# A change to a kernel

A Trainium2 kernel in raw Bass. Each change is traced through the code before it is run; then its result is given, and at the end why.

## The inputs

The reference program's inputs, by name, type and shape:

~~~text
x: float32 [16, 100, 256]
ctx_768: float32 [16, 361, 192]
mask_BxS2_bf1: bool [16, 361]
L0_attn_Wqkv: float32 [768, 256]
L0_attn_bqkv: float32 [768]
L0_attn_Wr: float32 [257, 16]
L0_attn_br: float32 [257]
L0_xattn_W_Q: float32 [256, 256]
L0_xattn_W_K: float32 [192, 256]
L0_xattn_W_V: float32 [192, 256]
L0_xattn_W_O: float32 [256, 256]
L0_xattn_ln_lat_g: float32 [256]
L0_xattn_ln_lat_b: float32 [256]
L0_xattn_ln_in_g: float32 [192]
L0_xattn_ln_in_b: float32 [192]
L0_ffn_U1: float32 [256, 64]
L0_ffn_V1: float32 [64, 1024]
L0_ffn_b1: float32 [1024]
L0_ffn_U2: float32 [1024, 64]
L0_ffn_V2: float32 [64, 256]
L0_ffn_b2: float32 [256]
L1_attn_qkv_w: float32 [768, 256]
L1_attn_qkv_b: float32 [768]
L1_attn_out_w: float32 [256, 256]
L1_attn_out_b: float32 [256]
L1_xattn_Wq: float32 [256, 256]
L1_xattn_Wk: float32 [192, 256]
L1_xattn_Wv: float32 [192, 256]
L1_xattn_Wo: float32 [256, 256]
L1_ffn_router_w: float32 [8, 256]
L1_ffn_router_b: float32 [8]
L1_ffn_w_up: float32 [8, 512, 256]
L1_ffn_w_down: float32 [8, 256, 512]
L1_ffn_shared_w_up: float32 [1, 512, 256]
L1_ffn_shared_w_down: float32 [1, 256, 512]
~~~

## The kernel

This version passes the check below. Parts that the changes do not touch are left out, as marked.

~~~python
from contextlib import ExitStack
import concourse.bass as bass
from concourse import mybir
from concourse.alu_op_type import AluOpType as ALU
ACT = mybir.ActivationFunctionType
AX = mybir.AxisListType.X
F32, BF16, U8 = mybir.dt.float32, mybir.dt.bfloat16, mybir.dt.uint8
F32R = mybir.dt.float32r
B, T, D = 16, 100, 256
S, DC = 361, 192
G = 4
GT = G * T
C = D // 128
CK = DC // 2
JT = [(0, 128), (128, 128), (256, S - 256)]
FF, RANK = 1024, 64
E, F = 8, 512
NE = E + 1
FC = F // 128
NR = 257
# ... lines 21 to 24 left out
PIECES = [0, 0, 1, 0, 2, 1]
WPIECES = [0, 1, 0, 2, 0, 1]
NSTACK = 16 * len(PIECES)
WSLOTS = 3
LAG = 3
# ... lines 30 to 39 stand in the diff
def nth(ring, phase, i):
    before = 0
    for name, uses in USES[ring].items():
        if name == phase:
            assert i < uses, (ring, phase, i)
            return before + i + 1
        before += uses
    raise KeyError(phase)
# ... lines 48 to 76 left out
class Self:
    heads, scale, hgs, keys, tiles, lead = 16, 0.25, 4, T, [(0, T)], 2
    def __init__(self, phase, relative, steps, last, then):
        self.p, self.relative, self.steps, self.last, self.then = phase, relative, steps, last, then
class Cross:
    keys, tiles, relative, last = S, JT, False, {}
    def __init__(self, phase, pre, heads, scale, masked, lead, steps):
        self.p, self.pre, self.heads, self.scale, self.masked = phase, pre, heads, scale, masked
        self.hgs, self.lead, self.steps = heads // 4, lead, steps
CROSS1 = Cross("C1", "P1", 8, float(32 ** -0.5), False, 1, C1_STEPS)
CROSS4 = Cross("C4", "P4", 16, 0.25, True, 2, C4_STEPS)
SELF0, SELF3 = Self("S0", True, S0_STEPS, S0_LAST, CROSS1), Self("S3", False, S3_STEPS, S3_LAST, CROSS4)
# ... lines 89 to 105 left out
def decoder(nc, a, out):
    with ExitStack() as ctx:
        def sb(name, shape, dt=F32):
            return ctx.enter_context(nc.sbuf_tensor(name, shape, dt))
# ... lines 110 to 113 left out
        def sem(name):
            return ctx.enter_context(nc.semaphore(name))
# ... lines 116 to 126 left out
        u2, v2 = sb("u2", [128, FF // 128, 128]), sb("v2", [128, D])
        b1c, one64 = sb("b1c", [128, FF // 128]), sb("one64", [128, 1])
        rw, rb = sb("rw", [128, C, E]), sb("rb", [T, E])
        rank8 = sb("rank8", [T, E])
        sele = sb("sele", [128, E, 128])
        ident = sb("ident", [128, 128])
        identb = sb("identb", [128, 128], BF16)
        mask16, mask32 = sb("mask16", [128, 8]), sb("mask32", [128, 4])
        negones = sb("negones", [T, 128], BF16)
        ones32 = sb("ones32", [128, 32])
        neghalf = sb("neghalf", [128, 4])
        alibi = sb("alibi", [T, 16, T], BF16)
# ... lines 139 to 154 left out
        oT = sb("oT", [128, 4, T])
        rec = sb("rec", [T, 16])
# ... lines 157 to 163 stand in the diff
        UNION = 51200
        union, union_r = sb_both("union", [128, UNION // 4])
# ... lines 166 to 183 left out
        vx = region(8672, 128, [2, 3, 512], F32)
        cT = region(20960, CK, [2, 2, S], F32)
        cx = region(26736, 128, [2, 3, DC], F32)
# ... lines 187 to 190 left out
        qtok = region(1600, 128, [GT], F32)
# ... lines 192 to 202 left out
        qp_dram = nc.dram_tensor("q_pieces", (3, D, GT), BF16).ap()
        banks = {r: [ctx.enter_context(nc.psum_tensor(f"{r}_{i}", [128, 512], F32)) for i in range(n)]
                 for r, n in DEPTH.items()}
        def bank(ring, n):
            return banks[ring][(n - 1) % DEPTH[ring]]
# ... lines 208 to 213 stand in the diff
            group_sems.append(s)
            return s
# ... lines 216 to 222 stand in the diff
        half_in = [gsem(f"half_in{i}") for i in range(2 * WSLOTS)]
        down_used = gsem("down_used")
        half_hi, half_lo = gsem("half_hi"), gsem("half_lo")
        x_hi, x_lo = gsem("x_hi"), gsem("x_lo")
        hid_hi_made = gsem("hid_hi_made")
        hid_lo_made = gsem("hid_lo_made")
        pieces_made = gsem("pieces_made")
        kTb_made = gsem("kTb_made")
        qbdb_made = gsem("qbdb_made")
        qbd_made = gsem("qbd_made")
        dshift_made = gsem("dshift_made")
        var_made = gsem("var_made")
        rstd_made = gsem("rstd_made")
        ln_done = gsem("ln_done")
        z_made = gsem("z_made")
        cz_made = gsem("cz_made")
        bias_made = gsem("bias_made")
# ... lines 240 to 254 stand in the diff
        s0_fills = [("content", 0), ("content", 1), ("content", 2), ("rows", 0), ("rows", 1)]
        for u in range(4 * G):
            s0_fills += [("content", u + 3)] if u + 3 < 4 * G else []
            s0_fills += [("rows", u + 2)] if u + 2 < 4 * G else []
        def pa_content(b, hg):
            return nth("pa", "S0", 7 + s0_fills.index(("content", 4 * b + hg)))
# ... lines 261 to 269 left out
        def wait_half_used(engine, k):
# ... lines 271 to 273 left out
            else:
                engine.wait_ge(full["pb"], nth("pb", "M5", e * FC + FC - 1))
        def half_parts(k):
            return wh_slots[k // 2 % WSLOTS][:, k % 2, :], experts_r[:, k // 2 % WSLOTS, k % 2 * 1024:(k % 2 + 1) * 1024]
        def kv_fill(L, b, ring, i):
            per = USES[ring][L.pre]
            if b == 0:
                return nth(ring, L.pre, i)
            return nth(ring, L.p, (2 if ring == "pk0" else 0) + (b - 1) * per + i)
# ... lines 283 to 298 stand in the diff
                for t, n in ((u1, "u1"), (v1, "v1"), (u2, "u2"), (v2, "v2"), (b1c, "b1c")):
                    act.dma_start(t[:], a[n]).then_inc(w_ffn, 16)
                act.dma_start(wqkv[3][:], a["wqkv3"]).then_inc(w_self3, 16)
                act.dma_start(bqk[3][:], a["bqk3"]).then_inc(w_self3, 16)
# ... lines 303 to 308 stand in the diff
                act.dma_start(colmask[0:S - 256, 2, :], a["maskT"][256:S, :]).then_inc(w_cross4, 16)
                act.dma_start(rowmask[:], a["mask"].rearrange("b s -> (b s)").partition_broadcast(T)).then_inc(w_cross4, 16)
# ... lines 311 to 314 left out
            def _(dve):
                nc.vector.memset(negones[:], -1.0).then_inc(made, 1)
                nc.vector.memset(ones32[:], 1.0).then_inc(made, 1)
# ... lines 318 to 324 stand in the diff
                pick = union[0:R, 300:303]
                hb = union[0:R, 400:400 + 130].bitcast(BF16)[:, 0:NR]
                mb = union[0:R, 600:600 + 130].bitcast(BF16)[:, 0:NR]
                lb = union[0:R, 800:800 + 130].bitcast(BF16)[:, 0:NR]
                r = union[0:R, 1000:1000 + NR]
# ... lines 330 to 340 left out
                nc.vector.tensor_scalar(r, hb, pick[:, 0:1], None, ALU.mult).then_inc(made, 1)
                dve.wait_ge(made, 12)
                nc.vector.scalar_tensor_tensor(out=r2, in0=mb, scalar=pick[:, 1:2], in1=r, op0=ALU.mult, op1=ALU.add).then_inc(made, 1)
                dve.wait_ge(made, 13)
                nc.vector.scalar_tensor_tensor(out=wstack[:], in0=lb, scalar=pick[:, 2:3], in1=r2, op0=ALU.mult, op1=ALU.add).then_inc(made, 1)
                dve.wait_ge(made, 14)
        with nc.Fori(0, B // G, 1) as g:
# ... lines 348 to 354 stand in the diff
                    sync.dma_start(qp_dram.rearrange("s (c p) t -> p s c t", p=128), pieces[:]).then_inc(pieces_out, 16)
                    sync.wait_ge(pieces_out, 16)
                    for s, piece in enumerate(PIECES):
                        sync.dma_start(qstack[16 * s:16 * s + 16], qp_dram[piece].rearrange("(h d) t -> d h t", d=16)).then_inc(qstack_in, 16)
                    for b in range(G):
                        if b < 2:
                            sync.wait_ge(full["pa"], nth("pa", "S0", 6))
                        else:
                            sync.wait_ge(full["pk1"], kv_fill(CROSS1, b - 2, "pk1", 0))
                            sync.wait_ge(full["pk0"], kv_fill(CROSS1, b - 2, "pk0", 0))
# ... lines 365 to 370 stand in the diff
                        src = a["ctxT"][bass.ds(g * G + b, 1)].rearrange("a d s -> (a d) s")
                        sync.dma_start(cT[:, b % 2, :, :], src.rearrange("(k p) s -> p k s", p=CK)).then_inc(cT_in[b % 2], 16)
                    for k in range(2 * WSLOTS, 2 * NE):
                        wait_half_used(sync, k - 2 * WSLOTS)
                        sync.dma_start(half(k), a["experts"][k // 2][:, k % 2 * 1024:(k % 2 + 1) * 1024]).then_inc(half_in[k % (2 * WSLOTS)], 16)
# ... lines 376 to 382 stand in the diff
                    def claim(ring, n):
                        if n > DEPTH[ring]:
                            pe.wait_ge(done[ring], n - DEPTH[ring])
                        return bank(ring, n)
                    def transpose_x(ph, src, ready, counts):
                        for b in range(G):
                            pe.wait_ge(ready, counts[b])
                            for c, ring in enumerate(("pk0", "pk1")):
                                n = nth(ring, ph, 0)
                                p = claim(ring, n) if b == 0 else bank(ring, n)
                                last = nc.tensor.transpose(p[:, b * T:(b + 1) * T], src[:, b, c * 128:(c + 1) * 128], ident[0:T, 0:T])
                                if b == G - 1:
                                    last.then_inc(full[ring], 1)
                    def wait_xT(ph):
                        pe.wait_ge(done["pk0"], nth("pk0", ph, 0))
                        pe.wait_ge(done["pk1"], nth("pk1", ph, 0))
# ... lines 399 to 411 left out
                    def positions():
                        pe.wait_ge(qstack_in, 16 * len(PIECES))
                        pe.wait_ge(pool_step, 1)
                        for k in range(13):
                            ring = "pa" if k % 2 == 0 else "pb"
# ... lines 417 to 448 left out
                    def values(L, b, i):
                        wv_l = wv[1] if L is CROSS1 else wv[4]
                        n = kv_fill(L, b, "pk1", (1 if L is CROSS1 else 0) + i)
                        p = claim("pk1", n)
                        j0, J = JT[i]
# ... lines 454 to 459 stand in the diff
                           start=True, stop=True).then_inc(full["pa"], 1)
                    def rows(L, b, hg):
                        s = b % 2
                        if L.relative:
                            pe.wait_ge(done["pa"], pa_content(b, hg))
                            p = claim("pa", pa_max(L, b, hg))
                            for h in range(4):
                                last = nc.tensor.transpose(p[0:T, h * T:(h + 1) * T], s0[:, s, 4 * hg + h, :], ident[0:T, 0:T])
# ... lines 468 to 474 stand in the diff
                            h = 4 * hg + u
                            last = mm(p[:, u * T:(u + 1) * T], qbdb[:, s, h * T:h * T + 128], kTb[:, h // 8, b * T:(b + 1) * T],
                                      start=False, stop=True, skip_group_check=True)
# ... lines 478 to 484 stand in the diff
                        s, d = b % 2, hg_of(L, b, hg)
                        if not L.relative:
                            pe.wait_ge(qbd_made, QBD[L.p] + b + 1)
                        j0, J = L.tiles[j]
                        p = claim("pb", pb_exp(L, b, hg, j))[0:J, 0:4 * T]
# ... lines 490 to 499 left out
                        mm(p, negones[:, 0:J], dshift[:, d % 4, :], start=False, stop=True).then_inc(full["pb"], 1)
# ... lines 501 to 528 left out
                    def epilogue(L, li, b, part):
                        per = 1 if L.relative else 3
# ... lines 531 to 567 left out
                    def attention(L, li):
# ... lines 569 to 586 left out
                        times_v(L, G - 1, L.hgs - 1)
                        for part in range(3):
# ... lines 589 to 599 stand in the diff
                    pe.wait_ge(w_cross1, 96)
                    attention(SELF0, 0)
                    transpose_x("X1", z, z_made, [b + 1 for b in range(G)])
                    wait_xT("X1")
# ... lines 604 to 610 left out
                    pe.wait_ge(done["pk0"], nth("pk0", "F2", 0))
                    NF = FF // 128
                    n_po = nth("po", "F2", 0)
                    for i in range(NF + LAG):
                        if i < NF:
                            n = nth("pb", "F2", i)
                            mm(claim("pb", n)[:, 0:GT], v1[:, i * 128:(i + 1) * 128], ptok, start=True, stop=True).then_inc(full["pb"], 1)
                        if i >= LAG:
                            f = i - LAG
                            if f == 0:
                                claim("po", n_po)
                            pe.wait_ge(done["pb"], nth("pb", "F2", f))
                            last = mm(bank("po", 1)[:, 0:GT], u2[:, f, :], hid[:, f, :], start=(f == 0), stop=(f == NF - 1))
# ... lines 624 to 632 stand in the diff
                    attention(SELF3, 3)
                    transpose_x("X4", x, ln_done, [LN["S3"] + b + 1 for b in range(G)])
                    wait_xT("X4")
                    for i in range(C):
                        project_T("pk0", nth("pk0", "C4", i), wq[4], 128 * i)
# ... lines 638 to 650 left out
                    for i in range(chunks + LAG):
# ... lines 652 to 661 left out
                        if i >= LAG:
# ... lines 663 to 669 left out
                            for k, (w, hs) in enumerate(steps):
                                for c in range(C):
                                    last = mm(yb[c][:, 0:GT], w[:, c * 128:(c + 1) * 128], hs, start=(u == 0 and k == 0), stop=(u == chunks - 1 and k == 2))
                                    if u == chunks - 1 and k == 2:
                                        last.then_inc(full["pa"], 1)
                            if f == FC - 1 and e + WSLOTS < NE:
                                last.then_inc(down_used, 1)
                        if i == FC:
# ... lines 678 to 682 left out
                            pe.wait_ge(done["pk0"], nth("pk0", "M5", 0))
                        if i % FC == 0 and 0 < i < chunks:
# ... lines 685 to 688 left out
                                pe.wait_ge(done["pk1"], nth("pk1", "X5", 0))
                            mm(bank("pk1", 1)[:, 0:GT], sele[:, e, :], ctop, start=True, stop=True).then_inc(full["pk1"], 1)
# ... lines 691 to 700 stand in the diff
                    def copy_xT(ph):
                        n = nth("pk0", ph, 0)
                        act.wait_ge(full["pk0"], n)
                        fn(xT[:, 0, :], bank("pk0", n)[:, 0:GT], ACT.Copy).then_inc(done["pk0"], 1)
                    def project_q(L):
                        for c in range(C):
                            n = nth("pk0", L.p, c)
                            act.wait_ge(full["pk0"], n)
                            fn(qT[:, c, :], bank("pk0", n)[:, 0:GT], ACT.Copy).then_inc(done["pk0"], 1)
                    def self_project(li, L):
                        for i in range(4):
                            n = nth("pk0", L.p, i)
                            act.wait_ge(full["pk0"], n)
                            dst = (qT if i < C else kT)[:, i % C, :]
                            fn(dst, bank("pk0", n)[:, 0:GT], ACT.Identity, bias=bqk[li][:, i:i + 1]).then_inc(done["pk0"], 1)
# ... lines 716 to 725 left out
                    def attention(L):
                        for u in range(G * L.hgs):
# ... lines 728 to 731 left out
                            for j, (j0, J) in enumerate(L.tiles):
                                n = pb_exp(L, b, hg, j)
                                act.wait_ge(full["pb"], n)
                                src, dst = bank("pb", n)[0:J, 0:4 * T], pT[0:J, d % 3, j, :]
# ... lines 736 to 758 left out
                    for k in range(1, 13, 2):
                        n = nth("pb", "S0", k // 2)
                        act.wait_ge(full["pb"], n)
                        fn(pos[:, :, 8 * k:8 * k + 8], bank("pb", n)[0:T, :].rearrange("p (i m) -> p m i", i=8), ACT.Copy).then_inc(done["pb"], 1)
# ... lines 763 to 766 left out
                    fn(xT[:, 0, :], bank("pk0", n)[:, 0:GT], ACT.Identity, bias=lat_gb[:, 2:3], scale=lat_gb[:, 0:1]).then_inc(done["pk0"], 1)
# ... lines 768 to 773 left out
                    fn(ptok, bank("pk0", n)[:, 0:GT], ACT.Copy).then_inc(done["pk0"], 1)
                    for i in range(FF // 128):
                        n = nth("pb", "F2", i)
                        act.wait_ge(full["pb"], n)
                        fn(hid[:, i, :], bank("pb", n)[:, 0:GT], ACT.Gelu_apprx_tanh, bias=b1c[:, i:i + 1]).then_inc(done["pb"], 1)
# ... lines 779 to 785 stand in the diff
                    project_q(CROSS4)
                    attention(CROSS4)
# ... lines 788 to 792 left out
                    for i in range(NE * FC + 1):
                        if i < NE * FC:
                            if i == FC + 1:
                                n = nth("pk0", "M5", 0)
                                act.wait_ge(full["pk0"], n)
                                fn(ctop[0:E, :], bank("pk0", n)[0:E, 0:GT], ACT.Copy).then_inc(done["pk0"], 1)
                            n = nth("pb", "M5", i)
                            act.wait_ge(full["pb"], n)
                            fn(hid[:, i % 4, :], bank("pb", n)[:, 0:GT], ACT.Silu).then_inc(done["pb"], 1)
# ... lines 802 to 812 left out
                def _(pool):
                    steps = [0]
                    def block_diagonal(L, b):
                        per = L.heads // C
                        m = mask16 if per == 8 else mask32
                        for c in range(C):
                            dst = qbd[:, b % 2, c * per * T:(c + 1) * per * T].rearrange("p (h t) -> p h t", h=per)
                            q = qT[:, c, b * T:(b + 1) * T].unsqueeze(1).broadcast_to([128, per, T])
                            ins = nc.gpsimd.tensor_tensor(dst, q, m[:].unsqueeze(2).broadcast_to([128, per, T]), ALU.mult)
                        ins.then_inc(qbd_made, 1)
                    def diagonal_shifts(L, b, hg):
# ... lines 824 to 828 left out
                        dst = dshift[:, d % 4, :].rearrange("p (h t) -> p h t", h=4)
# ... lines 830 to 837 left out
                    def inverse_std(what, b):
                        r = ASK[(what, b)]
                        P, n = (128, 3) if what == "cx" else (T, 1)
                        pool.wait_ge(var_made, r + 1)
                        nc.gpsimd.tensor_scalar(vare[0:P, r % 4, 0:n], mv[0:P, r % 4, 0:n, 1], EPS, None, ALU.add).then_inc(pool_step, 1)
                        steps[0] += 1
                        pool.wait_ge(pool_step, steps[0])
                        nc.gpsimd.tensor_tensor(rstd[0:P, r % 4, 0:n], vare[0:P, r % 4, 0:n], neghalf[0:P, 0:n], ALU.pow).then_inc(rstd_made, 1)
                    def attention(L):
                        ph = L.p
                        pool.wait_ge(done["pk0"], nth("pk0", ph, C - 1))
                        block_diagonal(L, 0)
                        for hg in range(L.lead):
                            diagonal_shifts(L, 0, hg)
                        if L.relative:
# ... lines 853 to 858 stand in the diff
                                inverse_std(ph, b - 1)
                            if u + L.lead < G * L.hgs:
                                diagonal_shifts(L, (u + L.lead) // L.hgs, (u + L.lead) % L.hgs)
                            if L is CROSS1 and hg == 0 and b + 2 < G:
                                inverse_std("cx", b + 2)
                            if L is CROSS1 and b > 0 and hg == L.hgs - 1:
                                inverse_std(ph, b - 1)
                            if L.relative and hg == 0 and b + 2 < G:
                                pool.wait_ge(full["pa"], pa_content(b, 3))
# ... lines 868 to 872 left out
                        if L is not SELF0:
                            inverse_std(ph, G - 1)
# ... lines 875 to 885 stand in the diff
                    attention(CROSS4)
# ... lines 887 to 892 left out
                def _(dve):
                    v = nc.vector
                    steps = [0]
                    def then(ins):
                        ins.then_inc(dve_step, 1)
                        steps[0] += 1
                        dve.wait_ge(dve_step, steps[0])
                    def copy_xT(ph):
                        n = nth("pk1", ph, 0)
                        dve.wait_ge(full["pk1"], n)
                        v.tensor_copy(xT[:, 1, :], bank("pk1", n)[:, 0:GT]).then_inc(done["pk1"], 1)
                    def moments(src, what, b):
                        r = ASK[(what, b)]
                        then(v.bn_stats(bn6[0:T, r % 4, :], src))
                        v.bn_aggr(mv[0:T, r % 4, 0, :], bn6[0:T, r % 4, :]).then_inc(var_made, 1)
                    def normalised(dst, src, what, b, signal):
# ... lines 909 to 921 stand in the diff
                            dve.wait_ge(full["pk1"], n)
                            v.tensor_tensor(v16[:, b, :, 0:16], bank("pk1", n)[0:T, 0:D].rearrange("p (h d) -> p h d", h=16),
                                            bv[li][:].rearrange("p (h d) -> p h d", h=16), ALU.add).then_inc(done["pk1"], 1)
                    def context_stats(b):
# ... lines 926 to 934 stand in the diff
                    def context_normalised(b):
                        s, r = b % 2, ASK[("cx", b)]
                        dve.wait_ge(rstd_made, r + 1)
                        for j, (j0, J) in enumerate(JT):
                            ins = v.tensor_scalar(cx[0:J, s, j, :], cx[0:J, s, j, :], mv[0:J, r % 4, j, 0:1], rstd[0:J, r % 4, j:j + 1], ALU.subtract, ALU.mult)
                            if j < 2:
                                then(ins)
                        ins.then_inc(cz_made, 1)
                    def turned(L, b):
                        n = kv_fill(L, b, "pk1", 0)
                        dve.wait_ge(full["pk1"], n)
                        v.tensor_scalar(cT[:, b % 2, 1, :], bank("pk1", n)[0:CK, 0:S], in_gb[:, 1:2], in_gb[:, 3:4], ALU.mult, ALU.add).then_inc(done["pk1"], 1)
                    def values(L, b, i):
                        s, (j0, J) = b % 2, JT[i]
                        n = kv_fill(L, b, "pk1", (1 if L is CROSS1 else 0) + i)
                        dve.wait_ge(full["pk1"], n)
                        src = bank("pk1", n)[0:J, 0:D]
# ... lines 952 to 957 stand in the diff
                        dve.wait_ge(done["pk0"], kv_fill(L, b, "pk0", USES["pk0"][L.pre] - 1))
                        v.tensor_copy(kxTb[:, b % 2, :, 0:S], kxT[:, b % 2, :, :]).then_inc(kTb_made, 1)
                    def mask_bias(b, batch):
                        row = rowmask[:, bass.ds(batch * S, S)]
                        v.tensor_scalar(rowbias[:, b % 2, :], row, 1.0, BIG, ALU.subtract, ALU.mult).then_inc(bias_made, 1)
                        for P, j0, j1 in ((128, 0, 2), (S - 256, 2, 3)):
                            col = colmask[0:P, j0:j1, bass.ds(batch, 1)].rearrange("p j a -> p (j a)")
                            v.tensor_scalar(colbias[0:P, b % 2, j0:j1], col, 1.0, BIG * CROSS4.scale, ALU.subtract, ALU.mult).then_inc(bias_made, 1)
# ... lines 966 to 978 stand in the diff
                        v.scalar_tensor_tensor(
                            out=s0[:, b % 2, 4 * hg:4 * hg + 4, :], in0=bank("pa", n)[0:T, 0:4 * T].rearrange("p (h t) -> p h t", h=4), scalar=SELF0.scale,
                            in1=pos.rearrange("p (h b) t -> p h b t", b=G)[:, 4 * hg:4 * hg + 4, b, :],
                            op0=ALU.mult, op1=ALU.add).then_inc(done["pa"], 1)
                    def wait_shift(L, b):
                        if b > 1:
                            dve.wait_ge(dshift_made, hg_of(L, b - 2, L.hgs - 1) + 1)
                    def row_maxima(L, b, hg):
# ... lines 987 to 989 left out
                        dve.wait_ge(full["pa"], n)
                        v.tensor_reduce(shift[:, b % 2, 4 * hg:4 * hg + 4], bank("pa", n)[0:T, 0:4 * T].rearrange("p (h t) -> p h t", h=4), AX, ALU.max).then_inc(done["pa"], 1)
                    def head_maxima(L, b, h):
# ... lines 993 to 998 left out
                        src, dst = bank("pa", n)[0:T, 0:S], shift[:, b % 2, h:h + 1]
                        if L.masked:
                            v.tensor_tensor_reduce(masked[:, h % 2, :], src, rowbias[:, b % 2, :], 1.0, -3.4e38, ALU.add, ALU.max, dst).then_inc(done["pa"], 1)
                        else:
                            v.tensor_reduce(dst, src, AX, ALU.max).then_inc(done["pa"], 1)
                    def epilogue(L, b, part):
                        per = 1 if L.relative else 3
                        if part == 0:
# ... lines 1007 to 1009 left out
                            H = L.heads
                            if L is CROSS1:
                                sums = p.rearrange("p (i r) -> p i r", r=32)[:, 8:16, 0]
                                heads = p[:, 0:D].rearrange("p (h d) -> p h d", h=H)
                            else:
                                sums = p.rearrange("p (i r) -> p i r", r=32)[:, :, 16]
                                heads = p.rearrange("p (i r) -> p i r", r=32)[:, :, 0:16]
                            then(v.reciprocal(rec[:, 0:H], sums))
# ... lines 1018 to 1024 stand in the diff
                        elif part == 1:
                            n = nth("ps", L.p, per * b + 1)
                            dve.wait_ge(full["ps"], n)
                            v.tensor_copy(onT[:].rearrange("p c t -> p (c t)"), bank("ps", n)[:, 0:C * T]).then_inc(done["ps"], 1)
# ... lines 1029 to 1064 left out
                    def attention(L):
# ... lines 1066 to 1078 left out
                        for u in range(G * L.hgs):
                            b, hg = divmod(u, L.hgs)
                            if L is SELF0 and b >= 2 and hg == 0:
                                context_stats(b - 2)
# ... lines 1083 to 1095 stand in the diff
                            normalised(z[:, 3, :], x[:, 3, :], "z", 3, z_made)
                            return
# ... lines 1098 to 1103 stand in the diff
                        n = nth("pk1", "S0", b)
                        dve.wait_ge(full["pk1"], n)
                        v.tensor_tensor(v16[:, b, :, 0:16], bank("pk1", n)[0:T, 0:D].rearrange("p (h d) -> p h d", h=16),
                                        bv[0][:].rearrange("p (h d) -> p h d", h=16), ALU.add).then_inc(done["pk1"], 1)
                        if b == 1:
                            dve.wait_ge(done["pk0"], nth("pk0", "S0", C - 1))
# ... lines 1110 to 1114 left out
                    for k in range(0, 13, 2):
                        n = nth("pa", "S0", k // 2)
                        w = min(8, T - 8 * k)
                        dve.wait_ge(full["pa"], n)
                        v.tensor_copy(pos[:, :, 8 * k:8 * k + w], bank("pa", n)[0:T, 0:64 * w].rearrange("p (i m) -> p m i", i=w)).then_inc(done["pa"], 1)
                    dve.wait_ge(done["pa"], nth("pa", "S0", 6))
                    dve.wait_ge(done["pb"], nth("pb", "S0", 5))
                    dve.wait_ge(w_cross1, 96)
                    attention(SELF0)
                    n = nth("pk1", "X1", 0)
                    dve.wait_ge(full["pk1"], n)
# ... lines 1126 to 1143 stand in the diff
                    copy_xT("X4")
                    attention(CROSS4)
# ... lines 1146 to 1148 left out
                    dve.wait_ge(pv_done, hg_of(CROSS4, G - 1, 3) + 1)
# ... lines 1150 to 1158 left out
                    v.tensor_tensor(c[0], bank("ps", n)[0:T, 0:G * E].rearrange("p (b e) -> p b e", b=G),
                                    rb[:].unsqueeze(1).broadcast_to([T, G, E]), ALU.add).then_inc(done["ps"], 1)
# ... lines 1161 to 1180 left out
                    v.tensor_tensor(c[11], c[7], over_e(top[:, 24:28]), ALU.mult).then_inc(comb_made, 1)
                    for i in range(NE * FC + 1):
                        if FC <= i < NE * FC:
                            e = i // FC - 1
                            if i % FC == 0:
                                dve.wait_ge(full["pk1"], nth("pk1", "M5", e))
                            dve.wait_ge(done["pb"], nth("pb", "M5", i))
                            v.tensor_tensor(hid[:, i % 4, :], hid[:, i % 4, :], bank("pk1", 1)[:, 0:GT], ALU.mult).then_inc(gated, 1)
# ... lines 1189 to 1191 left out
                            v.tensor_tensor(hid_lo[:, (i - 1) % 4, :], h, hid_hi[:, (i - 1) % 4, :].bitcast(F32), ALU.subtract).then_inc(hid_lo_made, 1)
                    for i in range(C):
# ... lines 1194 to 1209 stand in the diff
    import concourse.bacc as bacc
    from concourse.bass_utils import run_bass_kernel_spmd
# ... lines 1212 to 1255 left out
    a["rank8"] = np.tile(np.arange(E, 0, -1, dtype=f32), (T, 1))
# ... lines 1257 to 1276 left out
~~~

## The check

Each version is built for the chip and then run in the instruction-level simulator with its race detector on. The run must end, and the outputs must be finite and agree with the reference within bounds. A version can fail by a data race, a semaphore race, a deadlock, NaN or inf, wrong values, a read of memory that it has not written, or a refusal by the build. The simulator fills memory that was never written with NaN and refuses most reads of bytes that still belong to an earlier tile.

## Change 1, to the kernel above

~~~diff
--- before.py
+++ after.py
@@ -30,10 +30,10 @@
 USES = {
     "pk0": dict(X0=1, S0=4, P1=3, X1=1, C1=2 + 9, X2=1, F2=1, X3=1, S3=4, P4=2, X4=1, C4=2 + 6, X5=1, M5=1),
     "pk1": dict(X0=1, S0=4, P1=4, X1=1, C1=12, X2=1, X3=1, S3=4, P4=3, X4=1, C4=9, X5=1, M5=E),
-    "pa": dict(S0=7 + 32, C1=32, S3=16, C4=64, M5=2),
+    "pa": dict(S0=7 + 32, C1=32, F2=4, S3=16, C4=64, M5=2 + 4),
     "pb": dict(S0=6 + 16, C1=24, F2=8, S3=16, C4=48, M5=NE * FC),
     "po": dict(S0=4, C1=4, F2=1, S3=4, C4=4),
-    "ps": dict(S0=4, C1=12, F2=4, S3=12, C4=12, M5=5),
+    "ps": dict(S0=4, C1=12, S3=12, C4=12, M5=1),
     "pv": dict(S0=16, C1=8, S3=16, C4=16),
 }
 DEPTH = {"pa": 2, "pb": 2, "pk0": 1, "pk1": 1, "po": 1, "ps": 1}
@@ -157,7 +157,7 @@
         o = sb("o", [T, D])
         onT = sb("onT", [128, C, T])
         y = sb("y", [T, 2, D])
-        bn6 = sb("bn6", [128, 4, 6])
+        bn6, bn6_cx = sb("bn6", [128, 4, 6]), sb("bn6_cx", [128, 3, 6])
         mv = sb("mv", [128, 4, 3, 2])
         vare = sb("vare", [128, 4, 3])
         rstd = sb("rstd", [128, 4, 3])
@@ -208,6 +208,7 @@
         w_const, w_self0, w_cross1 = sem("w_const"), sem("w_self0"), sem("w_cross1")
         w_ffn, w_self3, w_cross4, w_router = sem("w_ffn"), sem("w_self3"), sem("w_cross4"), sem("w_router")
         made = sem("made")
+        x_in, y_out = sem("x_in"), sem("y_out")
         group_sems = []
         def gsem(name):
             s = sem(name)
@@ -216,7 +217,6 @@
         full = {r: gsem(f"{r}_full") for r in DEPTH}
         done = {r: gsem(f"{r}_done") for r in DEPTH}
         pv_done = gsem("pv_done")
-        x_in, y_out = gsem("x_in"), gsem("y_out")
         cx_in = [gsem("cx_in0"), gsem("cx_in1")]
         cT_in = [gsem("cT_in0"), gsem("cT_in1")]
         pieces_out, qstack_in = gsem("pieces_out"), gsem("qstack_in")
@@ -240,15 +240,16 @@
         gated = gsem("gated")
         logit_made, exp_made = gsem("logit_made"), gsem("exp_made")
         comb_made = gsem("comb_made")
+        vx_ones = gsem("vx_ones")
         dve_step, pool_step = gsem("dve_step"), gsem("pool_step")
         LN = {"S0": 0, "C1": 4, "F2": 8, "S3": 12, "C4": 16, "M5": 20}
-        asked = [("S0", 0), ("cx", 0), ("S0", 1), ("cx", 1), ("S0", 2), ("z", 0), ("z", 1), ("z", 2), ("S0", 3), ("z", 3)]
+        asked = [("S0", 0), ("z", 0), ("cx", 0), ("S0", 1), ("z", 1), ("cx", 1), ("S0", 2), ("z", 2), ("S0", 3), ("z", 3)]
         asked += [("cx", 2), ("cx", 3)] + [("C1", b) for b in range(G)]
         for ph in ("F2", "S3", "C4", "M5"):
             asked += [(ph, b) for b in range(G)]
         ASK = {k: i for i, k in enumerate(asked)}
         QBD = {"S0": 0, "C1": 4, "S3": 8, "C4": 12}
-        QBDB = {"C1": 0, "S3": 4, "C4": 8}
+        QBDB = {"C1": 0, "S3": 8, "C4": 16}
         KTB = {"C1": 0, "S3": 4, "C4": 5}
         def hg_of(L, b, hg):
             return {"S0": 0, "C1": 16, "S3": 24, "C4": 40}[L.p] + b * L.hgs + hg
@@ -283,16 +284,18 @@
         with nc.Block() as block:
             @block.sync
             def _(sync):
-                for t, n in ((ident, "ident"), (mask16, "mask16"), (mask32, "mask32"), (one64, "one64"),
-                             (neghalf, "neghalf"), (rank8, "rank8"), (alibi, "alibi")):
-                    sync.dma_start(t[:], a[n]).then_inc(w_const, 16)
-                sync.dma_start(union[0:NSTACK + 3, 0:NR], a["wr_stack"]).then_inc(w_const, 16)
-                sync.dma_start(union[0:NSTACK + 3, 300:303], a["w_pick"]).then_inc(w_const, 16)
+                sync.dma_start(z[:], a["x"][0:G].rearrange("b t d -> t b d")).then_inc(x_in, 16)
+                sync.dma_start(ident[:], a["ident"]).then_inc(w_const, 16)
                 sync.dma_start(wqkv[0][:], a["wqkv0"]).then_inc(w_self0, 16)
                 sync.dma_start(bqk[0][:], a["bqk0"]).then_inc(w_self0, 16)
                 sync.dma_start(bv[0][:], a["bv0"].partition_broadcast(T)).then_inc(w_self0, 16)
+                sync.dma_start(union[0:NSTACK + 3, 0:NR], a["wr_stack"]).then_inc(w_const, 16)
+                sync.dma_start(union[0:NSTACK + 3, 300:303], a["w_pick"]).then_inc(w_const, 16)
+                for t, n in ((mask16, "mask16"), (mask32, "mask32"), (one64, "one64"), (neghalf, "neghalf"), (rank8, "rank8")):
+                    sync.dma_start(t[:], a[n]).then_inc(w_const, 16)
             @block.scalar
             def _(act):
+                act.wait_ge(w_self0, 48)
                 for t, n in ((wq[1], "wq1"), (wk[1], "wk1"), (wv[1], "wv1"), (wo[1], "wo1"),
                              (lat_gb, "lat_gb"), (in_gb, "in_gb")):
                     act.dma_start(t[:], a[n]).then_inc(w_cross1, 16)
@@ -303,6 +306,7 @@
                 act.dma_start(bv[3][:], a["bv3"].partition_broadcast(T)).then_inc(w_self3, 16)
                 act.dma_start(bo3[:], a["bo3"].partition_broadcast(T)).then_inc(w_self3, 16)
                 act.dma_start(wo[3][:], a["wo3"]).then_inc(w_self3, 16)
+                act.dma_start(alibi[:], a["alibi"]).then_inc(w_self3, 16)
                 for t, n in ((wq[4], "wq4"), (wk[4], "wk4"), (wv[4], "wv4"), (wo[4], "wo4")):
                     act.dma_start(t[:], a[n]).then_inc(w_cross4, 16)
                 act.dma_start(colmask[:, 0:2, :], a["maskT"][0:256, :].rearrange("(j p) b -> p j b", p=128)).then_inc(w_cross4, 16)
@@ -318,7 +322,7 @@
                 nc.vector.memset(v16[:], 1.0).then_inc(made, 1)
                 nc.vector.memset(qbdb[:], 0.0).then_inc(made, 1)
                 nc.vector.memset(mv[:], 1.0).then_inc(made, 1)
-                dve.wait_ge(w_const, 144)
+                dve.wait_ge(w_const, 128)
                 nc.vector.tensor_copy(identb[:], ident[:]).then_inc(made, 1)
                 R = NSTACK + 3
                 w = union[0:R, 0:NR]
@@ -348,7 +352,6 @@
             with nc.Block() as block:
                 @block.sync
                 def _(sync):
-                    sync.dma_start(x[:], a["x"][bass.ds(g * G, G)].rearrange("b t d -> t b d")).then_inc(x_in, 16)
                     for k in range(2 * WSLOTS):
                         sync.dma_start(half(k), a["experts"][k // 2][:, k % 2 * 1024:(k % 2 + 1) * 1024]).then_inc(half_in[k], 16)
                     sync.wait_ge(pieces_made, 1)
@@ -365,6 +368,9 @@
                         src = a["ctx"][bass.ds(g * G + b, 1)].rearrange("a s d -> (a s) d")
                         sync.dma_start(cx[:, b % 2, 0:2, :], src[0:256, :].rearrange("(j p) d -> p j d", p=128)).then_inc(cx_in[b % 2], 16)
                         sync.dma_start(cx[0:S - 256, b % 2, 2, :], src[256:S, :]).then_inc(cx_in[b % 2], 16)
+                    sync.wait_ge(full["pk0"], nth("pk0", "X1", 0))
+                    sync.wait_ge(full["pk1"], nth("pk1", "X1", 0))
+                    sync.dma_start(z[:], a["x"][bass.ds((g + 1) % (B // G) * G, G)].rearrange("b t d -> t b d")).then_inc(x_in, 16)
                     for b in range(G):
                         L, u = (CROSS1, b + 2) if b < 2 else (CROSS4, b - 2)
                         sync.wait_ge(full["pk1"], kv_fill(L, u, "pk1", USES["pk1"][L.pre] - 1))
@@ -376,7 +382,6 @@
                     for b in range(G):
                         sync.wait_ge(ln_done, LN["M5"] + b + 1)
                         sync.dma_start(out[bass.ds(g * G + b, 1)].rearrange("a t d -> (a t) d"), x[:, b, :]).then_inc(y_out, 16)
-                    sync.wait_ge(y_out, 16 * G)
                 @block.tensor
                 def _(pe):
                     mm = nc.tensor.matmul
@@ -454,6 +459,8 @@
                         for k in range(2):
                             last = mm(p[0:J, 0:D], cT[:, b % 2, k, j0:j0 + J], wv_l[:, k, :], start=(k == 0), stop=(k == 1))
                         last.then_inc(full["pk1"], 1)
+                    def q_chunks(L, h):
+                        return min(C, (h + 1) // (L.heads // C) + 1)
                     def content(b, hg):
                         pe.wait_ge(qbd_made, QBD["S0"] + b + 1)
                         mm(claim("pa", pa_content(b, hg))[0:T, 0:4 * T], kT[:, hg // 2, b * T:(b + 1) * T], qbd[:, b % 2, hg * 4 * T:(hg + 1) * 4 * T],
@@ -468,7 +475,7 @@
                             last.then_inc(full["pa"], 1)
                             return
                         pe.wait_ge(kTb_made, KTB[L.p] + 1)
-                        pe.wait_ge(qbdb_made, QBDB[L.p] + b + 1)
+                        pe.wait_ge(qbdb_made, QBDB[L.p] + 2 * b + q_chunks(L, 4 * hg + 3))
                         p = claim("pa", pa_max(L, b, hg))
                         mm(p[:, 0:4 * T], identb[0:T, :], alibi[:, 4 * hg:4 * hg + 4, :].rearrange("p h t -> p (h t)"), start=True, stop=True)
                         for u in range(4):
@@ -478,7 +485,7 @@
                         last.then_inc(full["pa"], 1)
                     def head(L, b, h):
                         pe.wait_ge(kTb_made, KTB[L.p] + b + 1)
-                        pe.wait_ge(qbdb_made, QBDB[L.p] + b + 1)
+                        pe.wait_ge(qbdb_made, QBDB[L.p] + 2 * b + q_chunks(L, h))
                         mm(claim("pa", pa_max(L, b, h))[:, 0:S], qbdb[:, b % 2, h * T:h * T + 128], kxTb[:, b % 2, h // (L.heads // C), 0:S],
                            start=True, stop=True).then_inc(full["pa"], 1)
                     def exp_scores(L, b, hg, j):
@@ -589,11 +596,10 @@
                             epilogue(L, li, G - 1, part)
                     def three_products(parts):
                         return [(0, parts[0]), (1, parts[0]), (0, parts[1])]
-                    pe.wait_ge(w_const, 144)
+                    pe.wait_ge(w_const, 128)
                     pe.wait_ge(w_self0, 48)
                     pe.wait_ge(made, 14)
-                    pe.wait_ge(x_in, 16)
-                    transpose_x("X0", x, x_in, [16] * G)
+                    transpose_x("X0", z, x_in, [(g + 1) * 16] * G)
                     wait_xT("X0")
                     self_project(0, SELF0)
                     positions()
@@ -624,9 +630,9 @@
                     last.then_inc(full["po"], 1)
                     pe.wait_ge(done["po"], n_po)
                     for b in range(G):
-                        p = claim("ps", nth("ps", "F2", b))
-                        mm(p[0:T, 0:D], qtok[:, b * T:(b + 1) * T], v2[:], start=True, stop=True).then_inc(full["ps"], 1)
-                    pe.wait_ge(w_self3, 80)
+                        p = claim("pa", nth("pa", "F2", b))
+                        mm(p[0:T, 0:D], qtok[:, b * T:(b + 1) * T], v2[:], start=True, stop=True).then_inc(full["pa"], 1)
+                    pe.wait_ge(w_self3, 96)
                     transpose_x("X3", x, ln_done, [LN["F2"] + b + 1 for b in range(G)])
                     wait_xT("X3")
                     self_project(3, SELF3)
@@ -691,10 +697,10 @@
                     for i in range(C):
                         pe.wait_ge(done["pa"], nth("pa", "M5", i))
                     for b in range(G):
-                        p = claim("ps", nth("ps", "M5", 1 + b))
+                        p = claim("pa", nth("pa", "M5", C + b))
                         for c in range(C):
                             last = nc.tensor.transpose(p[0:T, c * 128:(c + 1) * 128], yT[:, c, b * T:(b + 1) * T], ident[:, :])
-                        last.then_inc(full["ps"], 1)
+                        last.then_inc(full["pa"], 1)
                 @block.scalar
                 def _(act):
                     fn = nc.scalar.activation
@@ -779,7 +785,7 @@
                     act.wait_ge(full["po"], 1)
                     fn(qtok, bank("po", 1)[:, 0:GT], ACT.Identity, bias=one64[:]).then_inc(done["po"], 1)
                     copy_xT("X3")
-                    act.wait_ge(w_self3, 80)
+                    act.wait_ge(w_self3, 96)
                     self_project(3, SELF3)
                     attention(SELF3)
                     copy_xT("X4")
@@ -853,6 +859,8 @@
                             block_diagonal(L, 1)
                         for u in range(G * L.hgs):
                             b, hg = divmod(u, L.hgs)
+                            if L is SELF0 and hg == 0 and b >= 2:
+                                inverse_std("z", b - 2)
                             if L is SELF0 and hg == 1 and b >= 2:
                                 inverse_std("cx", b - 2)
                             if L.hgs == 4 and b > 0 and hg == L.hgs - 1:
@@ -875,11 +883,13 @@
                     pool.memset(qstack[NSTACK:NSTACK + 3], 1.0).then_inc(pool_step, 1)
                     steps[0] += 1
                     pool.wait_ge(pool_step, 1)
-                    pool.wait_ge(w_const, 144)
+                    pool.wait_ge(w_const, 128)
                     attention(SELF0)
-                    for what, b in (("z", 0), ("z", 1), ("z", 2), ("S0", 3), ("z", 3)):
+                    for what, b in (("z", 2), ("S0", 3), ("z", 3)):
                         inverse_std(what, b)
                     attention(CROSS1)
+                    pool.wait_ge(pv_done, hg_of(CROSS1, G - 1, 1) + 1)
+                    pool.memset(vx[:], 1.0).then_inc(vx_ones, 1)
                     for b in range(G):
                         inverse_std("F2", b)
                     attention(SELF3)
@@ -909,13 +919,24 @@
                         r = ASK[(what, b)]
                         dve.wait_ge(rstd_made, r + 1)
                         v.tensor_scalar(dst, src, mv[0:T, r % 4, 0, 0:1], rstd[0:T, r % 4, 0:1], ALU.subtract, ALU.mult).then_inc(signal, 1)
-                    def add_x(src, b, ring_n=None):
-                        ins = v.tensor_tensor(y[:, b % 2, :], src, x[:, b, :], ALU.add)
+                    def add_x(src, b, ring_n=None, ring="ps", residual=None):
+                        ins = v.tensor_tensor(y[:, b % 2, :], src, (x if residual is None else residual)[:, b, :], ALU.add)
                         if ring_n is None:
                             then(ins)
                         else:
-                            ins.then_inc(done["ps"], 1)
-                            dve.wait_ge(done["ps"], ring_n)
+                            ins.then_inc(done[ring], 1)
+                            dve.wait_ge(done[ring], ring_n)
+                    def sums_and_norms(ph, first):
+                        for b in range(G + 1):
+                            if b < G:
+                                n = nth("pa", ph, first + b)
+                                if b > 1:
+                                    dve.wait_ge(ln_done, LN[ph] + b - 1)
+                                dve.wait_ge(full["pa"], n)
+                                add_x(bank("pa", n)[0:T, 0:D], b, n, "pa")
+                                moments(y[:, b % 2, :], ph, b)
+                            if b > 0:
+                                normalised(x[:, b - 1, :], y[:, (b - 1) % 2, :], ph, b - 1, ln_done)
                     def self_values(li, L):
                         for b in range(G):
                             n = nth("pk1", L.p, b)
@@ -926,9 +947,9 @@
                         s, r = b % 2, ASK[("cx", b)]
                         dve.wait_ge(cx_in[s], 32 * (b // 2 + 1))
                         for j, (j0, J) in enumerate(JT):
-                            then(v.bn_stats(bn6[0:J, j, :], cx[0:J, s, j, :]))
+                            then(v.bn_stats(bn6_cx[0:J, j, :], cx[0:J, s, j, :]))
                         for j, (j0, J) in enumerate(JT):
-                            ins = v.bn_aggr(mv[0:J, r % 4, j, :], bn6[0:J, j, :])
+                            ins = v.bn_aggr(mv[0:J, r % 4, j, :], bn6_cx[0:J, j, :])
                             if j < 2:
                                 then(ins)
                         ins.then_inc(var_made, 1)
@@ -952,6 +973,7 @@
                         if L is CROSS1:
                             ins = v.tensor_copy(vx[0:J, s, i, 0:D], src)
                         else:
+                            dve.wait_ge(vx_ones, 1)
                             ins = v.tensor_copy(vx[0:J, s, i, :].rearrange("p (h d) -> p h d", h=16)[:, :, 0:16], src.rearrange("p (h d) -> p h d", h=16))
                         ins.then_inc(done["pk1"], 1)
                     def keys_bf16(L, b):
@@ -966,13 +988,12 @@
                     def q_bf16(L, b):
                         per = L.heads // C
                         m = mask16 if per == 8 else mask32
-                        if b == 0:
-                            dve.wait_ge(done["pk0"], nth("pk0", L.p, C - 1))
                         for c in range(C):
+                            if b == 0:
+                                dve.wait_ge(done["pk0"], nth("pk0", L.p, c))
                             dst = qbdb[:, b % 2, c * per * T:(c + 1) * per * T].rearrange("p (h t) -> p h t", h=per)
                             q = qT[:, c, b * T:(b + 1) * T].unsqueeze(1).broadcast_to([128, per, T])
-                            ins = v.tensor_tensor(dst, q, m[:].unsqueeze(2).broadcast_to([128, per, T]), ALU.mult)
-                        ins.then_inc(qbdb_made, 1)
+                            v.tensor_tensor(dst, q, m[:].unsqueeze(2).broadcast_to([128, per, T]), ALU.mult).then_inc(qbdb_made, 1)
                     def content(b, hg):
                         n = pa_content(b, hg)
                         dve.wait_ge(full["pa"], n)
@@ -1018,7 +1039,7 @@
                             v.tensor_tensor(o[:].rearrange("p (h d) -> p h d", h=H), heads, rec[:, 0:H].unsqueeze(2).broadcast_to([T, H, D // H]), ALU.mult).then_inc(done["ps"], 1)
                             if L.relative:
                                 dve.wait_ge(done["ps"], n)
-                                add_x(o[:], b)
+                                add_x(o[:], b, residual=z)
                                 moments(y[:, b % 2, :], L.p, b)
                         elif L.relative:
                             return
@@ -1083,13 +1104,14 @@
                             for slot in range(len(L.tiles) + 1):
                                 steps_beside(L, b, hg, slot)
                             if L is SELF0 and b >= 2 and hg == 1:
+                                normalised(z[:, b - 2, :], x[:, b - 2, :], "z", b - 2, z_made)
                                 context_normalised(b - 2)
+                            if L is SELF0 and b >= 1 and hg == 3:
+                                dve.wait_ge(ln_done, b)
+                                moments(x[:, b - 1, :], "z", b - 1)
                         if L is SELF0:
-                            for b in range(3):
-                                moments(x[:, b, :], "z", b)
                             epilogue(L, G - 1, 0)
-                            for b in range(3):
-                                normalised(z[:, b, :], x[:, b, :], "z", b, z_made)
+                            normalised(z[:, 2, :], x[:, 2, :], "z", 2, z_made)
                             normalised(x[:, 3, :], y[:, 1, :], "S0", 3, ln_done)
                             dve.wait_ge(ln_done, LN["C1"])
                             moments(x[:, 3, :], "z", 3)
@@ -1098,6 +1120,8 @@
                         for part in range(3):
                             epilogue(L, G - 1, part)
                         normalised(x[:, G - 1, :], y[:, (G - 1) % 2, :], L.p, G - 1, ln_done)
+                    dve.wait_ge(x_in, (g + 1) * 16)
+                    dve.wait_ge(y_out, g * (16 * G))
                     copy_xT("X0")
                     dve.wait_ge(w_self0, 48)
                     for b in range(G):
@@ -1126,18 +1150,12 @@
                     v.tensor_scalar(xT[:, 1, :], bank("pk1", n)[:, 0:GT], lat_gb[:, 1:2], lat_gb[:, 3:4], ALU.mult, ALU.add).then_inc(done["pk1"], 1)
                     attention(CROSS1)
                     copy_xT("X2")
-                    for b in range(G):
-                        n = nth("ps", "F2", b)
-                        dve.wait_ge(full["ps"], n)
-                        add_x(bank("ps", n)[0:T, 0:D], b, n)
-                        moments(y[:, b % 2, :], "F2", b)
-                        normalised(x[:, b, :], y[:, b % 2, :], "F2", b, ln_done)
+                    sums_and_norms("F2", 0)
                     copy_xT("X3")
-                    dve.wait_ge(w_self3, 80)
+                    dve.wait_ge(w_self3, 96)
                     self_values(3, SELF3)
                     dve.wait_ge(done["pk0"], nth("pk0", "S3", 3))
                     v.tensor_copy(kTb[:], kT[:]).then_inc(kTb_made, 1)
-                    then(v.memset(vx[:, :, :, :], 1.0))
                     attention(SELF3)
                     dve.wait_ge(w_cross4, 112)
                     mask_bias(0, g * G)
@@ -1194,16 +1212,13 @@
                         n = nth("pa", "M5", i)
                         dve.wait_ge(full["pa"], n)
                         v.tensor_copy(yT[:, i, :], bank("pa", n)[:, 0:GT]).then_inc(done["pa"], 1)
-                    for b in range(G):
-                        n = nth("ps", "M5", 1 + b)
-                        dve.wait_ge(full["ps"], n)
-                        add_x(bank("ps", n)[0:T, 0:D], b, n)
-                        moments(y[:, b % 2, :], "M5", b)
-                        normalised(x[:, b, :], y[:, b % 2, :], "M5", b, ln_done)
+                    sums_and_norms("M5", C)
             nums = [s.num for s in group_sems]
             assert max(nums) - min(nums) == len(nums) - 1
             nc.gpsimd.sem_clear(range(min(nums), max(nums) + 1))
             nc.all_engine_barrier()
+        nc.sync.wait_ge(y_out, 16 * B)
+        nc.sync.wait_ge(x_in, 16 * (B // G + 1))
 def kernel(**inputs):
     import numpy as np
     import ml_dtypes
~~~

### Trace

1. Hunks in order.
- `USES`: F2's four fills and four of M5's move from `ps` to `pa`.
- New tile `bn6_cx` [128,3,6].
- `x_in`, `y_out` leave `group_sems` and are no longer cleared per trip.
- New `vx_ones`; `asked` reordered; `QBDB` doubled.
- Preamble: x group 0 loads into `z`; `alibi` moves to `w_self3`; act waits for `w_self0` 48.
- `w_const` 144→128, `w_self3` 80→96.
- Loop sync: x load removed; prefetch into `z` after X1; `y_out` wait removed.
- PE: `q_chunks` waits on `qbdb_made`; X0 reads `z`; F2 and M5 claim `pa`.
- Pool: "z" `inverse_std` inside S0; `vx` memset moves here from DVE.
- DVE: `add_x` residual, `sums_and_norms`, `bn6_cx`, `vx_ones` wait, per-chunk `q_bf16`, z moments and norms inside S0, trip-start waits.
- Final waits after the loop.

2. Load counts. `w_const`: ident, wr_stack, w_pick and five tiles give 8×16=128. `w_self3`: wqkv3, bqk3, bv3, bo3, wo3, alibi give 96. `alibi` is read in `rows` only after the `L.relative` return, so in S3, behind `pe.wait_ge(w_self3, 96)`. Both constants agree.

3. `x_in`. The preamble brings 16 and each trip adds 16. Trip g waits for (g+1)×16: 16, 32, 48, 64. Can the prefetch of trip g fill trip g's wait? It is issued only after `full` X1, which follows PE's X0 wait. DVE's trip-start wait precedes `copy_xT("X0")`, which PE needs before X1. One load is in flight at a time. The total is 80 = 16×(4+1). The last index is (3+1)%4×4=0, in bounds.

4. `y_out`. Each trip adds 64; the wait is g×64. On trip 1 the value 64 is exactly trip 0's four stores, since trip 1's stores wait on `ln_done` M5, which DVE posts later. The first write of `x` in a trip is DVE's S0 `normalised`, after this wait. The total 256 = 16×B is awaited after the loop, so the removed wait is replaced.

5. Prefetch into `z` against its last accesses. PE's X1 transposes end with `last.then_inc(full[ring], 1)` at b=3, after `z_made` 4. Sync waits for both rings. DVE's residual reads and "z" writes precede `z_made` 4. Is `z` aliased in `union`, where `hid` or `yT` could overwrite the prefetched input during F2 to M5? The declaration of `z` is left out. A read of `z` as C1's residual would also break; printed `add_x` defaults to `x`. The sync waits come after the cx loads for b=3, which wait for `kv_fill(CROSS1, 1, "pk1", 0)` = C1 index 0, later than X1 in the ring. The new waits are therefore already met and cannot block.

6. `z` within S0. `add_x(o[:], b, residual=z)` reads `z[:, b]` and is closed by `then`. `normalised(z[:, b-2])` at (b, hg 1) overwrites batch b−2. Its "z" moments sit at (b−1, hg 3) behind `ln_done` ≥ b−1, which requires that batch's epilogue and so its residual read. At the end, `epilogue(G-1)` reads `z[:,3]` before `z[:,3]` is rewritten. PE's X0 reads of `z` finish before `full` X0, which DVE awaits in `copy_xT` for `pk1`; the `pk1` increment is on the last transpose.

7. `asked` order on DVE: S0:0, z:1, cx:2, S0:3, z:4, cx:5, S0:6, z:7, S0:8, z:9.
- b=1: epilogue of batch 0 posts var 1. At hg 3, `ln_done` 1, then z0 posts var 2.
- b=2: hg 0 cx0 (3), S0-1 (4), hg 3 z1 (5).
- b=3: cx1 (6), S0-2 (7), z2 (8); then S0-3 (9), z3 (10).
`context_stats` at the top of hg 0 precedes the epilogue, matching the old cx0-before-S0-1 order. The counts match `ASK`.

8. Pool order: (1,3) S0-0; (2,0) z0; (2,1) cx0; (2,3) S0-1; (3,0) z1; (3,1) cx1; (3,3) S0-2; then z2, S0-3, z3. That is r=0..9 in sequence, so `rstd_made` r+1 means what it should.

9. Deadlock at `dve.wait_ge(ln_done, b)` after hg 3 of b? `normalised` S0 b−1 must be emitted by then. `S0_STEPS` is left out. The tail handles only `x[:,3]` and `S0_LAST` exists, so the placement for batch 2 cannot be read. If it fell after (b,3), DVE would wait on itself. The old tail ran `moments(x[:, 2])` straight after the loop with no wait on `ln_done`, which places that norm inside the loop or in `S0_LAST` steps there. Pool posts rstd for S0 b−1 at the top of (b,3), needing only var from earlier, so a slot in (b,3) fits.
Pool at (2,0) waits for var 2, posted by DVE after (1,3). DVE's steps in (1,3) need pool's shift for u=7, issued before (2,0). No cycle shows. `normalised z0` at (2,1) needs rstd 2, posted at pool (2,0).

10. Slots r%4 of `mv`, `bn6`, `rstd`.
- r=4 (z1, slot 0) is written at (2,3), after S0-0's norm.
- r=5 (cx1, slot 1) is written at (3,0); z0's norm read slot 1 at (2,1), with `then` waits in between.
- r=6 (slot 2) follows the cx0 norm at (2,1).
- r=7 (slot 3) at (3,3) follows `ln_done` 3.
- r=8 (slot 0) follows z1's norm at (3,1); r=9 (slot 1) follows the cx1 norm.
Pool's `vare`/`rstd` rewrites wait for var r+1, posted after those readers on DVE. Is the reader's completion covered? Each `moments` holds a `then`, and the Trainium skill, "PSUM — Partial Sum Buffer", gives VectorE's queue as strict FIFO; later DVE waits on DVE-posted counts lie between each pair. `bn6_cx` is written before it is read and removes sharing with the new z moments.

11. `qbdb_made`. Two increments per batch give C1 0–8, S3 8–16, C4 16–24. Head h reads columns h×T to h×T+128, reaching into head h+1. For C1, per=4: h=2 gives 1 and h=3 gives 2, correct since columns 300–428 cross 400. For per=8: h=6 gives 1, h=7 gives 2. In `rows`, hg 0 gives 1 (heads 0–3, columns under 428), hg 1 gives 2. The last head's overrun is unchanged. Chunk c waits for `done["pk0"]` index c, which writes `qT[:, c]`.

12. `pa` ring. S0 1–39, C1 40–71, F2 72–75, S3 76–91, C4 92–155, M5 156–161. `claim` 72 waits for done 70. In `sums_and_norms`, `add_x` posts `done["pa"]` and waits for n. `y[:, b%2]` at b=2 waits for `ln_done` LN+1, the norm of batch 0 emitted in trip b=1. M5 fills 158–161 follow PE's waits on 156 and 157. Var order is still b=0..3, and pool's waits are met since `moments` b precedes the norm of b−1. `mv` slots are four distinct. A [T,256] fp32 output fits one bank.

13. `vx` memset on pool, in SBUF, legal. It waits for `pv_done` 24, C1's last reader, which follows DVE's C1 writes to `vx`. Does region 8672–20960 overlap F2's `hid` or `ptok`? `qtok` spans 1600–3200 and is clear. The offsets of `hid` and `ptok` are left out. The old memset ran after F2, the new one runs during it, so an overlap would be a race. C4's copies wait for `vx_ones`, and PE's reads follow those copies. Pool reaches the memset before F2's `inverse_std`, with `pv_done` independent of it.

14. Weighing. Every printed count, ring index and order closes. The riskiest new accesses are the early `vx` memset, closed against C1 by `pool.wait_ge(pv_done, ...)` but open against unprinted F2 regions, and the long-lived prefetch into `z`, closed by the two X1 waits. No fault is shown by the printed lines, so a pass is forecast, with a data race as the next most likely outcome.

Verdict before the run: it passes the check (chance of passing: 62 in 100).

### Result

The version passed the check.

## Why change 1 passed

A near version failed with a data race:

~~~text
RaceCondition: Single-core race (core 0)
WRITE(bn6) without proper synchronization with prior op READ(bn6) which is DVE instruction #86, but this WRITE is only synchronized with DVE instructions through #85.
Prior Instruction I-4446 : DVE BNStatsAggregate wait:S[dve_step]>=19 out=[dt.float32@mv_set:[[24, 100], [1, 2]]] in=[dt.float32@bn6_set:[[24, 100], [1, 6]]]  update:S[var_made]++1
Current Instruction I-4448 : DVE BNStats wait:S[cx_in1]>=32 out=[dt.float32@bn6_set:[[24, 128], [1, 6]]] in=[dt.float32@union_set+7260:[[12800, 128], [1, 192]]]  update:S[dve_step]++1
~~~

From that version to this one (the hunks that bear on the fault; 4 others are left out):

~~~diff
--- before.py
+++ after.py
@@ -158,5 +158,5 @@
         onT = sb("onT", [128, C, T])
         y = sb("y", [T, 2, D])
-        bn6 = sb("bn6", [128, 4, 6])
+        bn6, bn6_cx = sb("bn6", [128, 4, 6]), sb("bn6_cx", [128, 3, 6])
         mv = sb("mv", [128, 4, 3, 2])
         vare = sb("vare", [128, 4, 3])
@@ -944,7 +948,7 @@
                         dve.wait_ge(cx_in[s], 32 * (b // 2 + 1))
                         for j, (j0, J) in enumerate(JT):
-                            then(v.bn_stats(bn6[0:J, j, :], cx[0:J, s, j, :]))
+                            then(v.bn_stats(bn6_cx[0:J, j, :], cx[0:J, s, j, :]))
                         for j, (j0, J) in enumerate(JT):
-                            ins = v.bn_aggr(mv[0:J, r % 4, j, :], bn6[0:J, j, :])
+                            ins = v.bn_aggr(mv[0:J, r % 4, j, :], bn6_cx[0:J, j, :])
                             if j < 2:
                                 then(ins)
~~~

The tightest spot is two neighbouring DVE instructions in S0. The change adds `moments(x[:, b - 1, :], "z", b - 1)` at `hg == 3`. Its `bn_aggr` posts `var_made` with no `then`, and `context_stats(b - 2)` opens the next batch, waiting only on `cx_in`.

`ASK[("z", 1)]` is 4, so that `bn_aggr` reads `bn6` slot 0. In the near version `context_stats(1)` then wrote `bn6[0:J, 0, :]`. The message matches. I-4446 reads `bn6_set` on 100 partitions with no offset. I-4448 waits `cx_in1>=32` and reads `union_set+7260`, which is 26736/4 + 3×192, or `cx[:, 1, 0, :]`. The z0 moments use slot 1 and escape, because the `then` after j=0 precedes the write to slot 1.

The rule comes from the message: a DVE write needs a wait or an explicit drain that covers the earlier DVE read, even on one engine. The write was covered through #85, and the reader is #86. The Trainium skill's "VectorE: DVE Perf Modes" measures same-engine read-after-write and does not say this of write-after-read; the pair on a chip is not run.

`bn6_cx` gives `context_stats` its own bytes. Its two S0 uses are separated by the `then` waits of the S0-1 and z1 `moments`. The original kernel shared `bn6` safely because its z moments ran after the loop, so none stood directly before `context_stats`.

The trace in hindsight. Step 10 decided it: its last sentence says `bn6_cx` "removes sharing with the new z moments", but it never found the z1 `bn_aggr` standing next to `context_stats(1)` on slot 0. It also leaned on "strict FIFO", which is queue order; the message shows the checker does not accept that as cover for a read. Step 14 ranked the `vx` memset and the `z` prefetch as riskiest instead. Steps 5, 9 and 13 rested on left-out lines: the declaration of `z`, `S0_STEPS`, and the offsets of `hid` and `ptok`. The pass settles those doubts for the simulator: no overlap race and no deadlock at `ln_done`.

To carry over. When a DVE helper is moved in raw Bass and its last instruction posts a semaphore that DVE itself does not wait on, find the DVE instructions up to the next wait or explicit drain that covers it, and compute the slots they write against the slot just read. A scratch tile indexed by `r % 4` in one helper and by `j` in another needs this check at every new adjacency.
